# A change to a kernel

A Trainium2 kernel in raw Bass. Each change is traced through the code before it is run; then its result is given, and at the end why.

## The inputs

The reference program's inputs, by name, type and shape:

~~~text
x: float32 [4, 512, 256]
cond_1024: float32 [4, 256]
L0_cond_W_z: float32 [256, 256]
L0_cond_U_z: float32 [256, 256]
L0_cond_C_z: float32 [256, 256]
L0_cond_b_z: float32 [256]
L0_cond_W_r: float32 [256, 256]
L0_cond_U_r: float32 [256, 256]
L0_cond_C_r: float32 [256, 256]
L0_cond_b_r: float32 [256]
L0_cond_W: float32 [256, 256]
L0_cond_U: float32 [256, 256]
L0_cond_C: float32 [256, 256]
L0_cond_b: float32 [256]
L0_ffn_w_r: float32 [256, 1]
L0_ffn_b_r: float32 [1]
L0_ffn_W1: float32 [256, 1024]
L0_ffn_b1: float32 [1024]
L0_ffn_W2: float32 [1024, 256]
L0_ffn_b2: float32 [256]
L1_cond_gate_w: float32 [768, 4]
L1_cond_gate_b: float32 [4]
L1_cond_time_w: float32 [256, 8]
L1_cond_time_b: float32 [8]
L1_cond_ew1: float32 [4, 256, 1024]
L1_cond_eb1: float32 [4, 1024]
L1_cond_ew2: float32 [4, 1024, 256]
L1_cond_eb2: float32 [4, 256]
L1_cond_sw1: float32 [256, 1024]
L1_cond_sb1: float32 [1024]
L1_cond_sw2: float32 [1024, 256]
L1_cond_sb2: float32 [256]
L1_ffn_wg: float32 [64, 256]
L1_ffn_shared_w1: float32 [1536, 256]
L1_ffn_shared_w2: float32 [256, 768]
L1_ffn_expert_w1: float32 [64, 1536, 256]
L1_ffn_expert_w2: float32 [64, 256, 768]
~~~

## The kernel

This version passes the check below. Parts that the changes do not touch are left out, as marked.

~~~python
from contextlib import ExitStack
import numpy as np
import concourse.bass as bass
from concourse import mybir
F32 = mybir.dt.float32
BF16 = mybir.dt.bfloat16
F16 = mybir.dt.float16
F32R = mybir.dt.float32r
U32 = mybir.dt.uint32
ALU = mybir.AluOpType
ACT = mybir.ActivationFunctionType
AX = mybir.AxisListType
P = 128
B, S, D = 4, 512, 256
# ... lines 15 to 17 left out
KH = HID // P
# ... lines 19 to 21 left out
SPAN = 40
LAST = S // SPAN * SPAN
# ... lines 24 to 44 left out
def up_columns(bank, f, n):
    at = (1 + f % 2) * B * SPAN
    return bank[6 + f // 2 % 2][:, at:at + n]
def block_columns(bank, span, d, n):
    q = (span + 1) % 2 if span + 1 < S // SPAN else span % 2
    return bank[2 * d + q][:, SPAN * KD * B:SPAN * KD * B + n]
def program(nc, A, out):
    with ExitStack() as ctx:
        def sb(name, shape, dt=F32):
            return ctx.enter_context(nc.sbuf_tensor(name, shape, dt))
        def sem(name):
            return ctx.enter_context(nc.semaphore(name))
        bank = [ctx.enter_context(nc.psum_tensor(f"bank{i}", [P, 512], F32)) for i in range(8)]
# ... lines 58 to 60 left out
        ident = sb("ident", [P, P])
        ones = sb("ones", [P, P])
# ... lines 63 to 65 left out
        FF = KD * HID + KH * D
# ... lines 67 to 71 left out
        b1, b2 = sb("b1", [P, KH]), sb("b2", [P, KD])
        W1, W2 = cut(0, KD, HID), cut(KD * HID, KH, D)
        s_up, s_down = sem("ffn_up_loaded"), sem("ffn_down_loaded")
        def load_ffn_up(eng):
            eng.dma_start(b1[:], A["L0_ffn_b1"]).then_inc(s_up, 16)
# ... lines 77 to 88 left out
        def load_gate(eng, raw):
# ... lines 90 to 93 left out
            eng.dma_start(raw[:, 0:KD * HID].rearrange("p (k f) -> p k f", k=KD),
                          A["L1_cond_sw1"].rearrange("(k p) f -> p k f", p=P)).then_inc(s_shared, 16)
            eng.dma_start(raw[:, KD * HID:FF].rearrange("p (f d) -> p f d", f=KH),
# ... lines 97 to 108 left out
        with ExitStack() as weights:
            raw = weights.enter_context(nc.sbuf_tensor("raw", [P, FF], F32))
# ... lines 111 to 113 left out
            blk = early.enter_context(nc.sbuf_tensor("ffn_out", [P, KD, B, S], F32))
            w16_1 = [halves[:, q, 0:KD * HID].rearrange("p (k f) -> p k f", k=KD) for q in range(2)]
            w16_2 = [halves[:, q, KD * HID:FF].rearrange("p (f d) -> p f d", f=KH) for q in range(2)]
            WIDE = B * SPAN
            steps_at, hid16_at = KD * WIDE, 3 * KD * WIDE
            full_at, scale_at = hid16_at + KH * WIDE, hid16_at + (KH + FULLS) * WIDE
            h_steps = raw[:, steps_at:hid16_at].bitcast(F16).rearrange("p (x q t c) -> p x q t c", x=2, q=2, t=SPAN)
            hid16 = raw[:, hid16_at:full_at].bitcast(F16).rearrange("p (x u c) -> p x u c", x=2, u=KH)
            full16 = raw[:, full_at:scale_at].rearrange("p (u c) -> p u c", u=FULLS)
            fsc, silu_c = raw[:, scale_at:scale_at + 18], raw[:, scale_at + 18:scale_at + 18 + KD * B].rearrange("p (k b) -> p k b", k=KD)
            tail = S - LAST
            x_last = raw[:, scale_at + 32:scale_at + 32 + KD * B * tail].rearrange("p (k b t) -> p k b t", k=KD, b=B)
            ffn_sems = [sem(name) for name in ("ffn_hidden_pre", "ffn_hidden_done", "ffn_hidden_high", "ffn_hidden_low", "ffn_block_pre", "ffn_block_done")]
            under = (w16_1, w16_2, h_steps, hid16, full16, blk, x_last, fsc, silu_c, b1, b2)
            gru(nc, sem, A, bank, xT, hist, ident, ones, ones_bf, condT, slot_row, s_x, s_const,
# ... lines 129 to 133 left out
            last_under = (w16_1, w16_2, lambda x, k: h_steps[:, x, LAST // SPAN % 2, 0:tail, k * B:(k + 1) * B],
                          [[hid16[:, x, u, 0:n_last] for u in range(KH)] for x in range(2)],
                          [full16[:, u, 0:n_last] for u in range(FULLS)], blk, x_last, fsc, silu_c, b1, b2)
            dense(nc, sem, A, bank, xT, hist, ident, ones, ones_bf, wr_rep, br,
                  (gw, gb, tw, tb, eb1, eb2), raw, dense_w, parts, last_under, ffn_sems,
# ... lines 139 to 152 left out
                eng.dma_start(ring[u][:], A["ew"][u]).then_inc(s_ew[u], 16)
        def name_rows(pool, to, e, s):
            for c in range(2):
                nc.gpsimd.tensor_copy(to[c][:], tok[c][:, e:e + 1]).then_inc(s, 1)
            pool.wait_ge(s, e * 2 + 2)
        def gather(pool, e):
            u = e % GOT
            name_rows(pool, idx[u], e, s_idx)
            for c in range(2):
                nc.gpsimd.indirect_dma_start(
                    out=got[u][c][:], out_offset=None, in_=ctx_rows[:, :],
                    in_offset=bass.IndirectOffsetOnAxis(ap=idx[u][c][:, 0:1], axis=0)).then_inc(s_got[u], 16)
        base_sems = routing(nc, sem, A, bank, xT, hist, ident, ones, ones_bf, idle_rows, slot_row, (turn, sw1, sw2), s_wg, s_sw, load_experts, gather,
                tok, ctx_rows, out, s_base)
        ring += [sb(f"ring{u}", [P, WROW]) for u in range(AHEAD, RING)]
        experts(nc, sem, A, bank, ident, ring, s_ew, got, last_rows, s_got, gather, name_rows, out, s_base, xT, hist, base_sems)
def gru(nc, sem, A, bank, xT, hist, ident, ones, ones_bf, condT, slot_row, s_x, s_const, load_ffn_up, load_ffn_down, load_next,
        up_loaded, down_loaded, shared_loaded, raw, shared_parts, under, ffn_sems, wr, wr_rep, idle_rows):
    with ExitStack() as own:
        def t(name, shape, dt=F32):
            return own.enter_context(nc.sbuf_tensor(name, shape, dt))
        w16_1, w16_2, h_steps, hid16, full16, blk, x_last, fsc, silu_c, b1, b2 = under
        STARTS = tuple(range(0, S, SPAN))
        LENGTHS = tuple(min(SPAN, S - at) for at in STARTS)
        SPANS = len(STARTS)
        FINAL = SPANS - 1
        EARLY = 2 * SPAN
        C2 = KD * B
        TOP_EXP = STATE_EXP = 14
        EXP_BITS, BIAS, MANTISSA = 0x7f800000, 127, 23
        U = t("U", [P, GATES, KD, D])
        W = t("W", [P, GATES, KD, D])
        Us = t("Us", [P, GATES, 2, KD, D], F16)
        W_part = [t(f"W_part{p}", [P, GATES, KD, D], F32R) for p in range(2)]
        x_part = [t(f"in_part{p}", [P, KD, B, S], F32R) for p in range(2)]
        C = t("C", [P, GATES, KD, D])
        bias_rows = t("bias_rows", [GATES * KD, P])
        bias = t("bias", [P, GATES * KD])
        cond_bias = t("cond_bias", [P, GATES * KD, B])
        vb = t("vb", [P, GATES, KD, B])
        zeros = t("zeros", [P, 512], BF16)
        peak = t("peak", [P, GATES])
        peaks = t("peaks", [GATES, 5])
        scales = t("scales", [GATES, 3 * GATES])
        scale = t("scale", [P, 3 * GATES + 1])
        ring = t("ring", [P, 2 * SEG, C2])
        nz, keep, step_in = t("nz", [P, C2]), t("keep", [P, C2]), t("step_in", [P, C2])
# ... lines 200 to 206 stand in the diff
        rh_low, step_low = t("rh_low", [P, C2, 3], F16), t("step_low", [P, C2, 3], F16)
        r, nz_one = r_h[:, :, 1], nz[:]
        z, cand = z_cand[:, :, 1], z_cand[:, :, 2]
        s_w = [sem(f"input_weights_loaded{g}") for g in range(GATES)]
        s_cw = [sem(f"cond_weights_loaded{g}") for g in range(GATES)]
        s_ct, s_uw = sem("cond_loaded"), sem("recurrent_loaded")
        s_whi, s_wlo = sem("input_weights_high"), sem("input_weights_low")
        s_xhi, s_xlo = sem("inputs_high"), sem("inputs_low")
        s_uhi, s_ulo = sem("recurrent_high"), sem("recurrent_low")
        s_xe, s_id, s_cb = sem("early_inputs_loaded"), sem("identity_loaded"), sem("biases_loaded")
        s_v, s_vb = sem("cond_term_and_biases_turned"), sem("cond_term_scaled")
        s_bias = sem("biases_copied_and_added")
        s_set = sem("constants_set")
        s_peak, s_pt, s_sc = sem("peaks_found"), sem("scale_products"), sem("scale_chain")
        s_scale = sem("scale_spread")
        s_xw, s_first, s_seed = sem("input_product"), sem("first_span_seeded"), sem("span_seeded")
        s_hhi, s_hlo, s_h, s_hr = sem("h_hi"), sem("h_lo"), sem("h_full"), sem("h_beside_r")
        s_rp, s_zp, s_cp = sem("r_pre"), sem("z_pre"), sem("cand_pre")
        s_r, s_z, s_nz, s_c = sem("r_done"), sem("z_done"), sem("one_less_z_done"), sem("cand_done")
        s_rhhi, s_rhlo = sem("rh_hi"), sem("rh_lo")
        s_khi, s_klo, s_k = sem("keep_hi"), sem("keep_lo"), sem("keep_full")
        s_shi, s_slo, s_s = sem("step_hi"), sem("step_lo"), sem("step_full")
        s_zero = sem("factors_set")
        s_hist = sem("hist_copied")
        s_nhi, s_nlo = sem("shared_weights_high"), sem("shared_weights_low")
        s_tz = sem("z_turned")
        s_f1, s_f2, s_f3 = sem("ffn_peaks_found"), sem("ffn_peaks_moved"), sem("ffn_scale_chain")
        s_w16hi, s_w16lo = sem("ffn_weights_high"), sem("ffn_weights_low")
        s_fup, s_gelu, s_fhi, s_flo, s_fdn, s_blk = ffn_sems
        s_silu = sem("cond_silu")
        s_bx = sem("inputs_added_to_block")
        names = (("W_r", "U_r", "C_r", "b_r"), ("W_z", "U_z", "C_z", "b_z"), ("W", "U", "C", "b"))
        PART_OF = ((0, 1), (0,))
        GROUPS = GATES * KD
        TERMS = KD * len(MEET)
        FIRST_HIGH_AT, FIRST_LOW_AT = TERMS + B, (13, 17)
        HIGH_AT, LOW_AT = 4, (7, 8)
        WIDE = B * SPAN
        pre = [[bank[2 * g + q][:, 0:SPAN * C2].rearrange("p (t m b) -> p t m b", t=SPAN, m=KD) for q in range(2)] for g in range(GATES)]
        def product(span, n):
            v = bank[6 + n // GATES][:, n % GATES * WIDE:] if span == 0 else bank[6 + n % 2]
            return v[:, 0:B * LENGTHS[span]].rearrange("p (b t) -> p b t", b=B)
        def pre_of(g, q, jj):
            return pre[g][q][:, jj].rearrange("p m b -> p (m b)")
        def steps_of(v, span):
            return v[:, :, :, STARTS[span]:STARTS[span] + LENGTHS[span]]
        def place(j):
            return j // SPAN, j % SPAN
        def part_of(p, j):
            if j < 0:
                return h_steps[:, p, 1, SPAN - 1]
            return h_steps[:, p, j // SPAN % 2, j % SPAN]
        def columns(span):
# ... lines 260 to 265 stand in the diff
        def ffn_piece(i, n=None):
            c = i % PAIRS
            if i < PAIRS:
                a, z = (c * 2 * P, (c + 1) * 2 * P) if n is None else (c * 2 * P + n * 64, c * 2 * P + (n + 1) * 64)
                return W1_raw[:, :, a:z], w16_1[0][:, :, a:z], w16_1[1][:, :, a:z]
            if n is None:
                return [v[:, 2 * c:2 * c + 2] for v in (W2_raw, w16_2[0], w16_2[1])]
            return [v[:, 2 * c + n // 2, n % 2 * P:(n % 2 + 1) * P] for v in (W2_raw, w16_2[0], w16_2[1])]
        def shared_piece(i, a=0, z=CHUNK):
            return [v[:, i * CHUNK + a:i * CHUNK + z] for v in (raw, shared_parts[0], shared_parts[1])]
        FFN_HIGH_AT = ((0, 28), (0, 29), (0, 34), (0, 35), (0, 39), (1, 2), (1, 3), (1, 5))
        FFN_LOW_AT = [(0, at) for at in range(29, 40)] + [(1, at) for at in (0, 1, 2, 3, 4, 5, 6, 9, 10, 15, 16, 21, 22, 27, 27, 28, 28, 33, 33, 34, 35)]
        BUSY = (2, 3, 4, 5, 10, 11, 16, 17, 22, 23, 28, 29, 34, 35, 38, 39)
        BUSY_FINAL = (1, 2, 3, 4, 5, 6, 7, 8, 9, 10, 12, 13, 20, 25, 26)
        SHARED_HIGH_AT = [(span, SPAN - 1) for span in range(3, 11)]
        SHARED_LOW_AT = [(span, at) for span in range(4, 12) for at in range(LOWS)]
        GELU_AT = (10, 11, 16, 17, 22, 23, 28, 29)
        SPLIT_AT = ((11, 12), (13, 14), (17, 18), (19, 20), (23, 24), (25, 26), (29, 30), (31, 32))
        BLOCK_AT, CLEAR_AT = (2, 3), (34, 35)
        GELU_FINAL_AT = (3, 4, 6, 7, 9, 10, 12, 13)
        SPLIT_FINAL_AT = ((4, 5), (6, 7), (8, 9), (10, 11), (12, 13), (14, 15), (16, 17), (18, 19))
        BLOCK_FINAL_AT, CLEAR_FINAL_AT, BLOCK_LAST_AT = (1, 2), (5, 8), (25, 26)
        ADD_BLOCK_AT, ADD_STATE_AT = (36, 37), (38, 39)
        ADD_BLOCK_FINAL_AT, ADD_STATE_FINAL_AT = (20, 21), (22, 23)
        ADD_BLOCK_LAST_AT, ADD_STATE_LAST_AT, KEEP_LAST_AT = (27, 28), (29, 30), 20
        UP_TERMS = [(k, w, 0) for k in range(KD) for w in range(2)] + [(k, 0, 1) for k in range(KD)]
        DOWN_TERMS = [(f, d, i) for f in range(KH) for d in range(KD) for i in range(len(MEET))]
        BEHIND_R = {36: [(5, 0, 0), (5, 0, 1)], 37: [(5, 0, 2), (6, 0, 0)], 38: [(6, 0, 1), (6, 0, 2)], 39: [(7, 0, 0), (7, 0, 1)]}
        AT_END = [(5, 1, 2), (6, 1, 0), (6, 1, 1), (6, 1, 2), (7, 1, 0), (7, 1, 1), (7, 1, 2), (7, 0, 2)]
        LAST_OF = {5: (5, 0, 2), 6: (6, 0, 2), 7: (7, 0, 2)}
        IN_ORDER = DOWN_TERMS[:5 * TERMS] + [(5, 1, 0), (5, 1, 1)]
        def state_group_at(j):
            for g in range(S // SEG - 1):
                at = (g + 1) * SEG
                while at % SPAN in (BUSY if at < FINAL * SPAN else BUSY_FINAL):
                    at += 1
                assert at < (g + 2) * SEG
                if at == j:
                    return g
            return None
        def up_products(window, jj):
            if window == FINAL:
                return (range(4 * jj, 4 * jj + 2), range(4 * jj + 2, 4 * jj + 4)) if jj < 12 else ((), ())
            return (), range(2 * jj, 2 * jj + 2) if jj < 4 * TERMS else ()
        def down_products(window, jj):
            if window == FINAL:
                n = 4 * (jj - 12)
                return (DOWN_TERMS[n:n + 2], DOWN_TERMS[n + 2:n + 4]) if 12 <= jj < 24 else ((), ())
# ... lines 314 to 323 left out
        with nc.Block() as block:
# ... lines 325 to 343 left out
            def _(act):
# ... lines 345 to 348 left out
                act.dma_start(ident[:], A["ident"]).then_inc(s_id, 16)
# ... lines 350 to 367 left out
                def gelu(F):
# ... lines 369 to 373 left out
                    nc.scalar.activation(full16[:, F % FULLS, 0:n], up_columns(bank, f, n), ACT.Gelu,
                                         scale=fsc[:, 9:10], bias=b1[:, f:f + 1]).then_inc(s_gelu, 1)
# ... lines 376 to 383 left out
                def ffn_scalar(window, jj):
                    if (window, jj) == (FINAL, KEEP_LAST_AT):
                        nc.scalar.activation(x_last, xT[:, :, :, LAST:S], ACT.Copy)
                    if window == FINAL:
                        if jj in GELU_FINAL_AT:
                            gelu((window - 1) * KH + GELU_FINAL_AT.index(jj))
# ... lines 390 to 396 left out
                    else:
                        if window >= 1 and jj in GELU_AT:
                            gelu((window - 1) * KH + GELU_AT.index(jj))
# ... lines 400 to 404 left out
                    if (window, jj) in FFN_HIGH_AT:
                        i = FFN_HIGH_AT.index((window, jj))
# ... lines 407 to 411 left out
                    if (window, jj) in SHARED_HIGH_AT:
                        i = SHARED_HIGH_AT.index((window, jj))
# ... lines 414 to 455 left out
            def _(pool):
                nc.gpsimd.memset(zeros[:], 0.0).then_inc(s_set, 1)
                nc.gpsimd.memset(ones[:], 1.0).then_inc(s_set, 1)
# ... lines 459 to 463 left out
            def _(dve):
# ... lines 465 to 485 left out
                for g in range(GATES):
                    last = nc.vector.tensor_reduce(peak[:, g:g + 1], U[:, g].rearrange("p k e -> p (k e)"), AX.X, ALU.max,
# ... lines 488 to 492 left out
                nc.vector.tensor_copy(bias[:], bank[1][:, GATES * C2:GATES * C2 + GATES * KD]).then_inc(s_bias, 1)
                dve.wait_ge(s_bias, 1)
                nc.vector.tensor_tensor(cond_bias[:], bank[1][:, 0:GATES * C2].rearrange("p (n b) -> p n b", b=B),
                                        bias[:].unsqueeze(2).to_broadcast([P, GATES * KD, B]), ALU.add).then_inc(s_bias, 1)
                dve.wait_ge(s_pt, 1)
                nc.vector.tensor_reduce(peaks[:, 0:1], bank[5][0:GATES, 0:P], AX.X, ALU.max).then_inc(s_sc, 1)
                dve.wait_ge(s_sc, 1)
                nc.vector.tensor_scalar(peaks[:, 0:1], peaks[:, 0:1], 1e-20, None, ALU.max).then_inc(s_sc, 1)
                dve.wait_ge(s_sc, 2)
                bits = peaks[:].bitcast(U32)
                nc.vector.tensor_scalar(bits[:, 1:2], bits[:, 0:1], EXP_BITS, None, ALU.bitwise_and).then_inc(s_sc, 1)
                dve.wait_ge(s_sc, 3)
                for c, e in ((2, TOP_EXP), (3, TOP_EXP + STATE_EXP)):
                    nc.vector.tensor_scalar(bits[:, c:c + 1], bits[:, 1:2], -1.0, float((2 * BIAS + e) << MANTISSA),
                                            ALU.mult, ALU.add)
                nc.vector.tensor_scalar(bits[:, 4:5], bits[:, 1:2], float((TOP_EXP + STATE_EXP) << MANTISSA), None,
                                        ALU.subtract).then_inc(s_sc, 1)
                dve.wait_ge(s_sc, 4)
                dve.wait_ge(s_id, 16)
                for c in range(3):
                    last = nc.vector.tensor_scalar(scales[:, c * GATES:(c + 1) * GATES], ident[0:GATES, 0:GATES],
                                                   peaks[:, 2 + c:3 + c], None, ALU.mult)
                last.then_inc(s_sc, 1)
                low_weights(GATES - 1)
                dve.wait_ge(s_pt, 2)
                nc.vector.tensor_copy(scale[:, 0:2 * GATES], bank[3][:, 0:2 * GATES])
                nc.vector.tensor_copy(scale[:, 2 * GATES + 2:3 * GATES], bank[3][:, 2 * GATES + 2:3 * GATES])
                nc.vector.tensor_scalar(scale[:, 2 * GATES:2 * GATES + 2], bank[3][:, 2 * GATES:2 * GATES + 2], 0.5, None, ALU.mult)
                nc.vector.tensor_scalar(scale[:, 3 * GATES:], bank[3][:, 2 * GATES + 1:2 * GATES + 2], -0.5, None, ALU.mult).then_inc(s_scale, 2)
                dve.wait_ge(s_scale, 2)
                dve.wait_ge(s_bias, 2)
                nc.vector.tensor_tensor(vb[:].rearrange("p g m b -> p g (m b)"),
                                        cond_bias[:].rearrange("p (g m) b -> p g (m b)", g=GATES),
                                        scale[:, GATES:2 * GATES].unsqueeze(2).to_broadcast([P, GATES, C2]), ALU.mult).then_inc(s_vb, 1)
                def first_span(n):
                    g, m = n // KD, n % KD
                    dve.wait_ge(s_xw, (n // GATES + 1) * GATES)
                    nc.vector.scalar_tensor_tensor(out=pre[g][0][:, :, m, :].rearrange("p t b -> p b t"), in0=product(0, n),
                                                   scalar=scale[:, GATES + g:GATES + g + 1],
                                                   in1=vb[:, g, m].unsqueeze(2).to_broadcast([P, B, SPAN]),
                                                   op0=ALU.mult, op1=ALU.add).then_inc(s_first, 1)
                dve.wait_ge(s_vb, 1)
                for n in range(GROUPS):
                    first_span(n)
                def low_recurrent(g):
                    dve.wait_ge(s_uhi, g + 1)
                    nc.vector.scalar_tensor_tensor(out=Us[:, g, 1], in0=U[:, g], scalar=scale[:, g:g + 1], in1=Us[:, g, 0],
                                                   op0=ALU.mult, op1=ALU.subtract).then_inc(s_ulo, 1)
                for g in range(GATES - 1):
                    low_recurrent(g)
                def low_part(low, factors, high):
                    return nc.vector.tensor_tensor_scan(low[:].rearrange("p c s -> p (c s)"), factors[:].rearrange("p c s -> p (c s)"),
# ... lines 545 to 597 stand in the diff
                    n = columns(F // KH)
                    high, low, whole = hid16[:, 0, F % KH, 0:n], hid16[:, 1, F % KH, 0:n], full16[:, F % FULLS, 0:n]
                    if part == 0:
                        if F == 0:
                            dve.wait_ge(s_f3, 8)
                        dve.wait_ge(s_gelu, F + 1)
                        if F >= KH:
                            dve.wait_ge(s_fdn, F + 1 - KH)
                        nc.vector.tensor_scalar(high, whole, fsc[:, 13:14], None, ALU.mult).then_inc(s_fhi, 1)
                    else:
                        dve.wait_ge(s_fhi, F + 1)
                        nc.vector.scalar_tensor_tensor(out=low, in0=whole, scalar=fsc[:, 13:14], in1=high,
                                                       op0=ALU.mult, op1=ALU.subtract).then_inc(s_flo, 1)
                def add_to_block(span, d):
                    dve.wait_ge(s_blk, 2 * KD * span + d + 1)
                    v = steps_of(blk, span)[:, d]
                    nc.vector.tensor_tensor(v, v, steps_of(xT, span)[:, d], ALU.add).then_inc(s_bx, 1)
                def add_state(span, d):
                    dve.wait_ge(s_bx, span * KD + d + 1)
                    dve.wait_ge(s_hist, -(-(STARTS[span] + LENGTHS[span]) // SEG))
                    v = steps_of(xT, span)[:, d]
                    nc.vector.tensor_tensor(v, v, steps_of(hist, span)[:, d], ALU.add)
                def layer_sums(window, jj):
                    for d in range(KD):
                        if window == FINAL:
                            if jj == ADD_BLOCK_FINAL_AT[d]:
                                add_to_block(window - 2, d)
                            if jj == ADD_STATE_FINAL_AT[d]:
                                add_state(window - 2, d)
                            if jj == ADD_BLOCK_LAST_AT[d]:
                                add_to_block(window - 1, d)
                            if jj == ADD_STATE_LAST_AT[d]:
                                add_state(window - 1, d)
                        elif window >= 2:
                            if jj == ADD_BLOCK_AT[d]:
                                add_to_block(window - 2, d)
                            if jj == ADD_STATE_AT[d]:
                                add_state(window - 2, d)
                def ffn_vector(window, jj):
                    layer_sums(window, jj)
                    if window == 0:
                        scale_step(fsc.bitcast(U32), jj)
                    for f in range(KH):
                        for part in range(2):
                            if window == FINAL and jj == SPLIT_FINAL_AT[f][part]:
                                split_hidden((window - 1) * KH + f, part)
                            if 1 <= window < FINAL and jj == SPLIT_AT[f][part]:
# ... lines 645 to 653 left out
                    if (window, jj) in SHARED_LOW_AT:
                        i, n = SHARED_LOW_AT.index((window, jj)) // LOWS, SHARED_LOW_AT.index((window, jj)) % LOWS
# ... lines 656 to 667 left out
                for j in range(S):
# ... lines 669 to 708 left out
                    if span + 2 < SPANS and jj in lows:
                        dve.wait_ge(s_xhi, span + 2)
                        low_inputs(span + 2, (lows.index(jj),))
# ... lines 712 to 715 left out
            def _(pe):
# ... lines 717 to 744 left out
                for g in range(GATES):
                    pe.wait_ge(s_cw[g], 16)
                    for m in range(KD):
                        at = (g * KD + m) * B
                        for k in range(KD):
                            last = nc.tensor.matmul(bank[1][:, at:at + B], C[:, g, k, m * P:(m + 1) * P], condT[:, k],
                                                    start=(k == 0), stop=(k == KD - 1), skip_group_check=True)
# ... lines 752 to 754 left out
                nc.tensor.matmul(bank[1][:, GATES * C2:GATES * C2 + GATES * KD], bias_rows[:], ident[0:GATES * KD, 0:GATES * KD],
                                 start=True, stop=True, skip_group_check=True).then_inc(s_v, 1)
# ... lines 757 to 759 left out
                def recur(g, q, jj, x, part):
                    for m in range(KD):
                        for k in range(KD):
                            for p in PART_OF[part]:
                                last = nc.tensor.matmul(pre[g][q][:, jj, m, :], Us[:, g, p, k, m * P:(m + 1) * P],
                                                        x[part][:, k * B:(k + 1) * B],
                                                        start=False, stop=False, skip_group_check=True)
                    return last
                def ffn_up(window, n):
# ... lines 769 to 775 left out
                    last = nc.tensor.matmul(up_columns(bank, f, columns(span)), w16_1[w][:, k, f * P:(f + 1) * P],
                                            h_steps[:, x, span % 2, 0:LENGTHS[span], k * B:(k + 1) * B],
                                            start=(i == 0 and window == FINAL), stop=(i == TERMS - 1), skip_group_check=True)
                    if i == TERMS - 1:
                        last.then_inc(s_fup, 1)
                def ffn_down(window, f, d, i):
# ... lines 782 to 789 left out
                    last = nc.tensor.matmul(block_columns(bank, span, d, columns(span)), w16_2[w][:, f, d * P:(d + 1) * P],
                                            hid16[:, x, F % KH, 0:columns(span)],
                                            start=False, stop=False, skip_group_check=True)
# ... lines 793 to 804 left out
                nc.tensor.transpose(bank[5][0:GATES, 0:P], peak[:], ident[:]).then_inc(s_pt, 1)
                pe.wait_ge(s_sc, 5)
                nc.tensor.matmul(bank[3][:, 0:3 * GATES], ones[0:GATES, :], scales[:], start=True, stop=True).then_inc(s_pt, 1)
                pe.wait_ge(s_vb, 1)
                pe.wait_ge(s_scale, 2)
                clear(1)
                pe.wait_ge(s_first, GROUPS)
                for s_ in (s_rp, s_zp, s_cp):
                    pe.sem_inc(s_, 1)
                for span in range(SPANS):
                    q = span % 2
                    ahead = list(input_product(span + 1)) if span + 1 < SPANS else []
                    for jj in range(LENGTHS[span]):
                        m = STARTS[span] + jj + 1
                        if m == 2:
                            pe.wait_ge(s_ulo, 1)
                        if m > 1:
                            pe.wait_ge(s_shi, m)
                            recur(0, q, jj, step, 0)
                            pe.wait_ge(s_slo, m)
                            recur(0, q, jj, step, 1).then_inc(s_rp, 1)
                        if m == 2:
                            pe.wait_ge(s_ulo, 2)
                        if m > 1:
                            state = [part_of(p, STARTS[span] + jj - 1) for p in range(2)]
                            pe.wait_ge(s_hhi, m)
                            recur(1, q, jj, state, 0)
                            pe.wait_ge(s_hlo, m)
                            recur(1, q, jj, state, 1).then_inc(s_zp, 1)
                        (up_beside_z, up_later), (down_beside_z, down_later) = up_products(span, jj), down_products(span, jj)
                        if jj < len(ahead):
                            if jj == 0:
                                pe.wait_ge(s_xlo, (span + 1) * KD)
                            ahead[jj]()
                        if span:
                            for n in up_beside_z:
                                ffn_up(span, n)
                            if down_beside_z and span < FINAL:
                                pe.wait_ge(s_r, m)
                            for f, d, i in down_beside_z:
                                ffn_down(span, f, d, i)
                        if m == 2:
                            pe.wait_ge(s_ulo, 3)
                        if m > 1:
                            pe.wait_ge(s_rhhi, m)
                            recur(2, q, jj, reset, 0)
                            pe.wait_ge(s_rhlo, m)
                            recur(2, q, jj, reset, 1).then_inc(s_cp, 1)
                        if span:
                            for n in up_later:
                                ffn_up(span, n)
                            if down_later and span < FINAL:
# ... lines 857 to 862 stand in the diff
                                pe.wait_ge(s_seed, (span + 1) * GROUPS * B)
                            pe.wait_ge(s_khi, m)
                            recur(0, nq, njj, kept, 0)
                            pe.wait_ge(s_klo, m)
# ... lines 867 to 880 stand in the diff
            return own.enter_context(nc.sbuf_tensor(name, shape, dt))
        gw, gb, tw, tb, b1, b2 = context
        w16_1, w16_2, h16, hid16, full16, blk, x_last, fsc, silu_c, fb1, fb2 = under
        UP = KD * HID
        PIECES = raw.shape[1] // S
        w1 = [[v[:, 0:UP].rearrange("p (k f) -> p k f", k=KD) for v in q] for q in parts]
        w2 = [[v[:, UP:].rearrange("p (f d) -> p f d", f=KH) for v in q] for q in parts]
        ws = work[:, 0:S]
        mask = work[:, S:2 * S].bitcast(U32)
        ge = work[:, 2 * S:4 * S].bitcast(BF16).rearrange("p (j t) -> p j t", t=S)
        xs = [t(f"x_part{p}", [P, KD, B, S], F32R) for p in range(2)]
        hid = [t(f"hid_part{p}", [P, KH, S], F32R) for p in range(2)]
        full = t("hid_full", [P, 2, S])
        tmp = t("tmp", [P, KD, S])
        wcol = t("wcol", [P, S // P])
        sums = t("sums", [P, 3, KD, B])
        gate_in = t("gate_in", [P, 3, KD, B])
        mod = t("mod", [B, 2 * NE0])
        lg = t("lg", [B, 3, NE0])
        sm = t("sm", [B, 8])
        score = t("score", [B, 8])
        top = t("top", [B, 8])
        idx = t("idx", [B, 8], U32)
        idxf = t("idxf", [B, TOP0])
        wk = t("wk", [B, TOP0])
        off = t("off", [B, TOP0, 2])
        ck = t("ck", [B, TOP0, 3])
        ckd = t("ckd", [B, B, TOP0, 3])
        coef = t("coef", [P, B, TOP0, 3])
        s_tup, s_tf, s_thi, s_tlo, s_tdn, s_tblk = ffn_sems
        s_sp, s_s = sem("scores_pre"), sem("scores_done")
        s_tp, s_t = sem("scores_turned"), sem("score_cols")
        s_ge, s_cnt, s_m = sem("compared"), sem("counted"), sem("mask_done")
        s_bx, s_y = sem("last_sums"), sem("layer0_done")
        s_ew = [sem(f"expert_loaded{k}") for k in range(TOP0)]
        s_g = sem("gate_chain")
        s_gin, s_gp, s_ex = sem("gate_in_done"), sem("gate_pre"), sem("gate_exp")
        s_idx, s_ckd, s_cf = sem("experts_chosen"), sem("coef_rows"), sem("coef_spread")
        s_coef = sem("coef_done")
        s_xhi, s_xlo = sem("x_high"), sem("x_low")
        s_whi, s_wlo = sem("weights_high"), sem("weights_low")
        s_fp, s_f, s_flo = sem("hidden_pre"), sem("hidden_done"), sem("hidden_low")
        s_dp, s_d = sem("block_pre"), sem("block_done")
        s_add = sem("block_added")
        GATE_STEPS = 6
        up = (bank[2], bank[3], bank[4], bank[7])
        CHOSEN = B
        at, n_last, tail_up, tail_acc = last_span
        before = S // SPAN * KH
# ... lines 930 to 933 left out
        with nc.Block() as block:
            @block.sync
            def _(sp):
                sp.wait_ge(s_idx, 1)
                for n in range(B * TOP0):
# ... lines 939 to 945 left out
                    sp.dma_start(raw[:, 0:UP].rearrange("p (k f) -> p k f", k=KD),
                                 A["L1_cond_ew1"][one].rearrange("o (k p) f -> p (o k) f", p=P)).then_inc(s_ew[k], 16)
                    sp.dma_start(raw[:, UP:].rearrange("p (f d) -> p f d", f=KH),
                                 A["L1_cond_ew2"][one].rearrange("o (f p) d -> p (o f) d", p=P)).then_inc(s_ew[k], 16)
                    sp.dma_start(b1[:, u], A["L1_cond_eb1"][one].rearrange("o p f -> p (o f)")).then_inc(s_ew[k], 16)
# ... lines 951 to 954 left out
            def _(pe):
# ... lines 956 to 961 left out
                def turn_scores(b):
                    pe.wait_ge(s_s, b + 1)
                    for j in range(S // P):
                        last = nc.tensor.transpose(bank[1][:, j * P:(j + 1) * P], ws[:, j * P:(j + 1) * P], ident[:])
# ... lines 966 to 971 left out
                def tail_up_tile(f):
                    if f >= 4:
                        pe.wait_ge(s_tf, before + f - 3)
                    for i in range(KD * len(MEET)):
                        k, (w, x) = i // len(MEET), MEET[i % len(MEET)]
                        last = nc.tensor.matmul(tail_up(f), w16_1[w][:, k, f * P:(f + 1) * P], h16(x, k),
                                                start=(i == 0), stop=(i == KD * len(MEET) - 1), skip_group_check=True)
                    last.then_inc(s_tup, 1)
                def tail_down(f):
                    pe.wait_ge(s_tlo, before + f + 1)
                    for d in range(KD):
                        for w, x in MEET:
                            last = nc.tensor.matmul(tail_acc(d), w16_2[w][:, f, d * P:(d + 1) * P], hid16[x][f],
                                                    start=(f == 0 and w == 0 and x == 0), stop=(f == KH - 1 and x == 1),
                                                    skip_group_check=True)
# ... lines 987 to 1014 left out
                def gate():
# ... lines 1016 to 1018 left out
                    nc.tensor.matmul(bank[1][0:B, 0:2 * NE0], ones[0:1, 0:B], tb[:], start=False, stop=True).then_inc(s_gp, 1)
# ... lines 1020 to 1022 left out
                    nc.tensor.matmul(bank[0][0:B, 0:NE0], ones[0:1, 0:B], gb[:], start=False, stop=True).then_inc(s_gp, 1)
# ... lines 1024 to 1050 left out
                nc.tensor.matmul(bank[1][:, 0:B * TOP0 * 3], ones[0:B, :],
# ... lines 1052 to 1063 left out
            def _(act):
# ... lines 1065 to 1088 left out
                def split(b, k):
                    act.wait_ge(s_ew[k], b * 64 + 64)
                    for i in range(PIECES):
                        piece = slice(i * S, (i + 1) * S)
                        nc.scalar.activation(parts[place(k)][0][:, piece], raw[:, piece], ACT.Copy).then_inc(s_whi, 1)
# ... lines 1094 to 1107 left out
                for b in range(B):
                    for f in range(KH):
                        hidden(b, f, b1[:, 0])
# ... lines 1111 to 1132 left out
                for n in range(B * TOP0):
                    b, k = n // TOP0, n % TOP0
                    m = CHOSEN + n
                    for f in range(KH):
                        hidden(m, f, b1[:, 1 + k])
# ... lines 1138 to 1144 left out
            def _(dve):
# ... lines 1146 to 1190 left out
                dve.wait_ge(s_tblk, S // SPAN * 2 * KD)
# ... lines 1192 to 1196 left out
                def split(b, k):
                    for i in range(PIECES):
                        piece = slice(i * S, (i + 1) * S)
                        dve.wait_ge(s_whi, expert(b, k) * PIECES + (i + 1))
                        nc.vector.tensor_tensor(parts[place(k)][1][:, piece], raw[:, piece],
# ... lines 1202 to 1225 left out
                for f in range(KH):
# ... lines 1227 to 1232 left out
                    if f in (4, 5, 6):
                        a, z = REGIONS[f - 4]
                        last = nc.vector.tensor_reduce(sums[:, f - 4], xT[:, :, :, a:z], AX.X, ALU.add)
# ... lines 1236 to 1250 left out
                nc.vector.tensor_reduce(sm[:, 0:1], lg[:, 1], AX.X, ALU.max, negate=True).then_inc(s_g, 1)
# ... lines 1252 to 1258 left out
                chain(nc.vector.tensor_reduce(sm[:, 3:4], top[:, 0:TOP0], AX.X, ALU.add))
# ... lines 1260 to 1269 left out
                for b in range(B):
                    last = nc.vector.tensor_scalar(ckd[:, b].rearrange("q k r -> q (k r)"),
                                                   ck[:].rearrange("q k r -> q (k r)"), ident[0:B, b:b + 1], None, ALU.mult)
# ... lines 1273 to 1296 left out
def routing(nc, sem, A, bank, xT, hist, ident, ones, ones_bf, idle_rows, slot_row, weights, s_wg, s_w, load_next, gather, tok, ctx_rows, out, s_out):
    with ExitStack() as own:
        def t(name, shape, dt=F32):
            return own.enter_context(nc.sbuf_tensor(name, shape, dt))
# ... lines 1301 to 1316 left out
        before = t("before", [P, 1])
# ... lines 1318 to 1341 left out
        with nc.Block() as block:
# ... lines 1343 to 1364 left out
            def _(pe):
                pe.wait_ge(s_wg, 16)
                for i in range(TILES):
# ... lines 1368 to 1371 left out
                    for k in range(KD):
                        last = nc.tensor.matmul(bank[i % 4][:, k * P:k * P + P + NE], hist[:, k, b, o:o + P], turn[:, k],
                                                start=(k == 0), stop=(k == KD - 1), skip_group_check=True)
                    last.then_inc(s_rt, 1)
                def turn_base(b):
                    pe.wait_ge(s_sum, b + 1)
                    for j in range(BT):
                        for k in range(KD):
                            last = nc.tensor.transpose(down[j // 2][:, (j % 2) * D + k * P:(j % 2) * D + (k + 1) * P],
                                                       xT[:, k, b, j * P:(j + 1) * P], ident[:])
# ... lines 1382 to 1384 left out
                for b in range(B):
                    pe.wait_ge(s_xlo, b + 1)
                    for f in range(KF):
# ... lines 1388 to 1401 left out
                        if b == B - 1 and f == 2:
                            pe.wait_ge(s_ot, 1)
                            nc.tensor.transpose(bank[6][:, 0:P], order[:, 1, 0:P], ident[:])
                            nc.tensor.transpose(bank[7][0:CAP - P, 0:P], order[:, 1, P:CAP], ident[:]).then_inc(s_ot, 1)
                    for d in range(KD):
# ... lines 1407 to 1414 left out
                        if b == 0 and d == 0:
                            pe.wait_ge(s_dense, GROUPS)
                            for j in range(HALF):
                                last = nc.tensor.transpose(bank[6 + j // 4][:, (j % 4) * P:(j % 4 + 1) * P],
                                                           left[:, 2 * j:2 * j + 2].rearrange("p h e -> p (h e)"), ident[:])
# ... lines 1420 to 1503 left out
            def _(dve):
# ... lines 1505 to 1512 left out
                for g in range(GROUPS):
                    dve.wait_ge(s_rc, (g + 1) * GT)
                    logits = rows[:, of[g], P:P + NE]
                    chain(nc.vector.tensor_reduce(st[:, 0, of[g]], logits, AX.X, ALU.max))
                    nc.vector.tensor_tensor(left[:, of[g]], logits, spread(0, g), ALU.subtract).then_inc(s_lg, 1)
                for g in range(GROUPS):
                    dve.wait_ge(s_ex, g + 1)
                    chain(nc.vector.tensor_reduce(st[:, 1, of[g]], gates[:, of[g]], AX.X, ALU.add))
# ... lines 1521 to 1528 left out
                    nc.vector.tensor_reduce(st[:, 0, of[g]], top8[:, of[g]], AX.X, ALU.add)
# ... lines 1530 to 1539 left out
                chain(nc.vector.tensor_tensor_scan(cum[:], ones[:, 0:1].to_broadcast([P, TH]), maskT, 0.0, ALU.mult, ALU.add))
# ... lines 1541 to 1565 left out
def experts(nc, sem, A, bank, ident, ring, s_w, got, last_rows, s_got, gather, name_rows, out, s_base, xT, hist, base_sems):
# ... lines 1567 to 1570 left out
    with ExitStack() as own:
        def t(name, shape, dt=F32):
            return own.enter_context(nc.sbuf_tensor(name, shape, dt))
# ... lines 1574 to 1597 left out
        with nc.Block() as block:
# ... lines 1599 to 1634 left out
            def _(pe):
                def turn_in(e):
                    pe.wait_ge(s_got[e % GOT], (e // GOT + 1) * 32)
                    for k in range(KD):
                        last = nc.tensor.transpose(turned_in[e % 2][:, k], got[e % GOT][0][:, k * (P + NE):k * (P + NE) + P], ident[:])
                    last.then_inc(s_tin, 1)
                def turn_base(h):
# ... lines 1642 to 1645 left out
                    for j in range(2 * h, 2 * h + 2):
                        for k in range(KD):
                            last = nc.tensor.transpose(bank[7][:, j % 2 * D + k * P:j % 2 * D + (k + 1) * P],
                                                       xT[:, k, B - 1, j * P:(j + 1) * P], ident[:])
                    last.then_inc(s_bt, 1)
                def turn_out(e):
                    pe.wait_ge(s_ye, e + 1)
                    pe.wait_ge(s_xe, NE)
                    for c, (a, z) in enumerate(CAPS):
                        for k in range(KD):
                            last = nc.tensor.transpose(turned_out[e % 2][c][:, k * P:(k + 1) * P], ye[e % 2][:, k, a:z], ident[:])
# ... lines 1657 to 1750 left out
def _layout(inputs):
# ... lines 1752 to 1767 left out
    a["ident"] = np.eye(P, dtype=np.float32)
# ... lines 1769 to 1784 left out
~~~

## The check

Each version is built for the chip and then run in the instruction-level simulator with its race detector on. The run must end, and the outputs must be finite and agree with the reference within bounds. A version can fail by a data race, a semaphore race, a deadlock, NaN or inf, wrong values, a read of memory that it has not written, or a refusal by the build. The simulator fills memory that was never written with NaN and refuses most reads of bytes that still belong to an earlier tile.

## Change 1, to the kernel above

~~~diff
--- before.py
+++ after.py
@@ -200,7 +200,7 @@
         keep_part = t("keep_part", [P, 2, C2], F16)
         tz, lift = t("tz", [P, C2]), t("lift", [P, 1])
         half_c, turn_c = t("half_c", [P, KD, B]), t("turn_c", [P, KD, B])
-        peak4, peak3 = t("peak4", [P, 3, 4]), t("peak3", [P, 3])
+        peak4, peak3 = t("peak4", [P, 3, 8]), t("peak3", [P, 3])
         fpeak, fdiag = t("fpeak", [3, 1]), t("fdiag", [3, 3])
         r_h, z_cand = t("r_h", [P, C2, 3]), t("z_cand", [P, C2, 3])
         rh_high, step_high = t("rh_high", [P, C2, 3], F16), t("step_high", [P, C2, 3], F16)
@@ -260,6 +260,8 @@
             return B * LENGTHS[span]
         CHUNK, LOWS = 512, 4
         LOW = CHUNK // LOWS
+        HALF_CHUNK = CHUNK // 2
+        W2_PEAKS_AT = (11, 12, 14, 15, 16, 18, 19, 20)
         PAIRS = KH // 2
         W1_raw = raw[:, 0:KD * HID].rearrange("p (k f) -> p k f", k=KD)
         W2_raw = raw[:, KD * HID:].rearrange("p (f d) -> p f d", f=KH)
@@ -545,53 +547,53 @@
                                                         high[:].rearrange("p c s -> p (c s)"), 0.0, ALU.mult, ALU.subtract)
                 def peak_of(v, c, n):
                     dve.wait_ge(v[0], v[1])
-                    nc.vector.tensor_reduce(peak4[:, c, n:n + 1], raw[:, (c * 4 + n) * CHUNK:(c * 4 + n + 1) * CHUNK], AX.X, ALU.max,
+                    nc.vector.tensor_reduce(peak4[:, c, n:n + 1], raw[:, (c * 8 + n) * HALF_CHUNK:(c * 8 + n + 1) * HALF_CHUNK], AX.X, ALU.max,
                                             apply_absolute_value=True).then_inc(s_f1, 1)
                 def scale_step(bits, jj):
-                    if 3 <= jj < 7:
+                    if 3 <= jj < 11:
                         peak_of(up_loaded, 0, jj - 3)
-                    if jj == 7:
-                        nc.vector.tensor_reduce(peak4[:, 2], b1[:].rearrange("p (n a) -> p n a", n=4), AX.X, ALU.max,
+                    if jj == 2:
+                        nc.vector.tensor_reduce(peak4[:, 2], b1[:].rearrange("p (n a) -> p n a", n=8), AX.X, ALU.max,
                                                 apply_absolute_value=True).then_inc(s_f1, 1)
-                    if jj in (11, 12, 14, 15):
-                        peak_of(down_loaded, 1, (11, 12, 14, 15).index(jj))
-                    if jj == 16:
-                        dve.wait_ge(s_f1, 9)
+                    if jj in W2_PEAKS_AT:
+                        peak_of(down_loaded, 1, W2_PEAKS_AT.index(jj))
+                    if jj == 21:
+                        dve.wait_ge(s_f1, 17)
                         nc.vector.tensor_reduce(peak3[:], peak4[:], AX.X, ALU.max).then_inc(s_f1, 1)
-                    if jj == 18:
+                    if jj == 22:
                         dve.wait_ge(s_f2, 1)
                         nc.vector.tensor_reduce(fpeak[:], bank[5][0:3, SPAN * C2:SPAN * C2 + P], AX.X, ALU.max).then_inc(s_f3, 1)
                         dve.wait_ge(s_f3, 1)
                         nc.vector.tensor_scalar(fpeak[:], fpeak[:], 1e-20, None, ALU.max).then_inc(s_f1, 1)
-                    if jj == 19:
-                        dve.wait_ge(s_f1, 11)
+                    if jj == 23:
+                        dve.wait_ge(s_f1, 19)
                         nc.vector.tensor_scalar(fdiag[:], ident[0:3, 0:3], fpeak[:, 0:1], None, ALU.mult).then_inc(s_f1, 1)
-                    if jj == 22:
+                    if jj == 24:
                         dve.wait_ge(s_f2, 2)
                         nc.vector.tensor_copy(fsc[:, 0:3], bank[5][:, SPAN * C2 + P:SPAN * C2 + P + 3]).then_inc(s_f3, 1)
-                    if jj == 23:
+                    if jj == 25:
                         dve.wait_ge(s_f3, 2)
                         nc.vector.tensor_scalar(bits[:, 3:6], bits[:, 0:3], EXP_BITS, None, ALU.bitwise_and).then_inc(s_f3, 1)
-                    if jj == 24:
+                    if jj == 26:
                         dve.wait_ge(s_f3, 3)
                         nc.vector.tensor_scalar(bits[:, 6:8], bits[:, 3:5], -1.0, float((2 * BIAS + TOP_EXP) << MANTISSA),
                                                 ALU.mult, ALU.add).then_inc(s_f3, 1)
                         nc.vector.tensor_scalar(bits[:, 9:10], bits[:, 3:4], float((TOP_EXP + STATE_EXP) << MANTISSA), None,
                                                 ALU.subtract)
-                    if jj == 25:
+                    if jj == 27:
                         nc.vector.tensor_scalar(bits[:, 16:17], bits[:, 4:5], float(TOP_EXP << MANTISSA), None, ALU.subtract)
                         nc.vector.scalar_tensor_tensor(out=fsc[:, 11:12], in0=fsc[:, 3:4], scalar=float(D), in1=fsc[:, 5:6],
                                                        op0=ALU.mult, op1=ALU.add).then_inc(s_f3, 1)
-                    if jj == 26:
+                    if jj == 28:
                         dve.wait_ge(s_f3, 5)
                         nc.vector.tensor_scalar(bits[:, 12:13], bits[:, 11:12], EXP_BITS, None, ALU.bitwise_and).then_inc(s_f3, 1)
-                    if jj == 27:
+                    if jj == 29:
                         dve.wait_ge(s_f3, 6)
                         nc.vector.tensor_scalar(bits[:, 13:14], bits[:, 12:13], -1.0, float((2 * BIAS + TOP_EXP - 1) << MANTISSA),
                                                 ALU.mult, ALU.add)
                         nc.vector.tensor_scalar(bits[:, 15:16], bits[:, 12:13], float((TOP_EXP - 1) << MANTISSA), None,
                                                 ALU.subtract).then_inc(s_f3, 1)
-                    if jj == 28:
+                    if jj == 30:
                         dve.wait_ge(s_f3, 7)
                         nc.vector.tensor_tensor(fsc[:, 17:18], fsc[:, 15:16], fsc[:, 16:17], ALU.mult).then_inc(s_f3, 1)
                 def split_hidden(F, part):
@@ -857,6 +859,14 @@
                                 pe.wait_ge(s_tz, m)
                             for f, d, i in down_later:
                                 ffn_down(span, f, d, i)
+                        if span == 0 and jj == 22:
+                            pe.wait_ge(s_f1, 18)
+                            nc.tensor.matmul(bank[5][0:3, SPAN * C2:SPAN * C2 + P], peak3[:], ident[:], start=False, stop=False,
+                                             skip_group_check=True).then_inc(s_f2, 1)
+                        if span == 0 and jj == 24:
+                            pe.wait_ge(s_f1, 20)
+                            nc.tensor.matmul(bank[5][:, SPAN * C2 + P:SPAN * C2 + P + 3], ones[0:3, :], fdiag[:], start=False, stop=False,
+                                             skip_group_check=True).then_inc(s_f2, 1)
                         nq, njj = (q, jj + 1) if jj < LENGTHS[span] - 1 else (1 - q, 0)
                         if 1 < m < S:
                             if njj == 0:
@@ -867,14 +877,6 @@
                             recur(0, nq, njj, kept, 1)
                         if m == S:
                             keep_busy(nc, bank[5], ones_bf, idle_rows[:], 4)
-                        if span == 0 and jj == 17:
-                            pe.wait_ge(s_f1, 10)
-                            nc.tensor.matmul(bank[5][0:3, SPAN * C2:SPAN * C2 + P], peak3[:], ident[:], start=False, stop=False,
-                                             skip_group_check=True).then_inc(s_f2, 1)
-                        if span == 0 and jj == 20:
-                            pe.wait_ge(s_f1, 12)
-                            nc.tensor.matmul(bank[5][:, SPAN * C2 + P:SPAN * C2 + P + 3], ones[0:3, :], fdiag[:], start=False, stop=False,
-                                             skip_group_check=True).then_inc(s_f2, 1)
 def dense(nc, sem, A, bank, xT, hist, ident, ones, ones_bf, wr_rep, br, context, raw, work, parts, under, ffn_sems, last_span, s_gate, load_next, idle_rows):
     with ExitStack() as own:
         def t(name, shape, dt=F32):
~~~

### Trace

1. The hunks in order.
 - `peak4` grows from [P,3,4] to [P,3,8], 48 bytes more per partition.
 - `HALF_CHUNK = 256` and `W2_PEAKS_AT`, eight positions, are added.
 - `peak_of` reads 256 columns of `raw` instead of 512 and indexes `c * 8 + n`.
 - `scale_step`: the W1 peaks run at jj 3..10. The `b1` reduction moves from jj 7 to jj 2. The W2 peaks run at eight positions and the chain at 21..30, with new `s_f1` thresholds.
 - PE: the two bank 5 matmuls move from jj 17 and 20, after the kept products, to jj 22 and 24, before them. Their thresholds become 18 and 20.

2. Shapes of the peaks. The tables use KH as 8 (eight entries in `SPLIT_AT`, f up to 7 in `LAST_OF`). So HID = 1024, and with KD = 2, `FF` = 2048 + 2048 = 4096. For c = 0: n = 0 reads raw 0:256, n = 3 reads 768:1024, n = 7 reads 1792:2048, which ends W1. For c = 1: n = 0 reads 2048:2304 and n = 7 reads 3840:4096. All columns are covered once. `b1` is [P,8], so `n=8` gives [P,8,1], reduced to `peak4[:, 2]` of [P,8]. All are fp32 SBUF operands on VectorE. `peak3` takes [P,3,8] to [P,3], and all 24 columns have been written by then. The shapes hold.

3. Counts on `s_f1`. jj 2 gives 1. jj 3..10 give 2..9. The eight down peaks give 10..17, the last at jj 20. jj 21 waits for 17 and raises 18. PE waits for 18. jj 22 raises 19, jj 23 waits for 19 and raises 20, and PE waits for 20. Every increment comes from DVE in its own order. The counts agree.

4. Counts on `s_f3`. jj 22 gives 1, waited on in the same block; jj 24 gives 2; jj 25 waits 2 and gives 3; jj 26 waits 3 and gives 4; jj 27 gives 5; jj 28 waits 5 and gives 6; jj 29 waits 6 and gives 7; jj 30 waits 7 and gives 8. The positions 26 and 27 for `bits[:, 6:8]` and `fsc[:, 11:12]` keep the old order. jj 27 reads `fsc[:, 3:4]` and `fsc[:, 5:6]`, written at jj 25 and covered by the wait for 3 at jj 26. The first FFN high piece sits at (0, 28), after the scale of jj 26. `split_hidden` with F = 0 waits for 8 in window 1. These hold.

5. Could the moved PE matmuls and the DVE waits form a cycle? PE at jj 22 has m = 23. Before its matmul it needs `s_shi`, `s_slo`, `s_hhi`, `s_hlo`, `s_rhhi` and `s_rhlo` at 23. After it come the kept products with `s_khi`. DVE waits for `s_f2` 1 in its own jj 22. If `ffn_vector` runs after the low part of rh, PE reaches the matmul and DVE is freed. If it runs before that, both stop. The DVE loop body at lines 669 to 708 and the lines 712 to 715 are left out, so the place of the call is not printed. Putting the matmuls ahead of the `s_khi` wait is what a call between rh and keep would need. No cycle is shown by the printed lines; it stays a residual risk.

6. Bank 5 with the later times. `pre[2][1]` is bank 5, columns 0:320, and the scratch is 320:448 and 448:451. During span 0 the recurrences use q = 0, for g = 2 bank 4. The span 1 seeds for g = 2 depend on products n = 4 and 5. With six terms per product, their last matmuls are at jj 29 and 35. PE reaches jj 29 only past step factors (`s_shi` 30) that DVE makes after its jj 24 copy. The copy at jj 24 waits for `s_f2` 2. DVE's read at jj 22 waits for `s_f2` 1, and PE's second write at jj 24 waits for `s_f1` 20, raised after that read through the jj 22 waits on `s_f3` 1. No collision of bank 5 follows; the flags stay `start=False` at the same columns.

7. Who writes `b1` before the jj 2 read? `load_ffn_up` does `eng.dma_start(b1[:], A["L0_ffn_b1"]).then_inc(s_up, 16)`. The only printed DVE wait tied to that load is in `peak_of`: `dve.wait_ge(v[0], v[1])` with `up_loaded`, first called under `if 3 <= jj < 11:`. In the old order, jj 3 waited and jj 7 read `b1`, so the read was covered. In the new order, DVE reaches jj 2, runs `if jj == 2: nc.vector.tensor_reduce(peak4[:, 2], b1[:]...)` with no wait inside the block, and only at jj 3 waits on `up_loaded`.

8. Could another wait cover it? Before jj 2 the printed DVE waits are on `s_bias`, `s_pt`, `s_sc`, `s_id`, `s_scale`, `s_vb`, `s_xw` and `s_uhi`: constants, products and recurrent weights. In window 0, `layer_sums` adds nothing, since it acts only for window >= 2. None carries the completion of the `b1` DMA. An order of issue would not help either: the Trainium skill, DMA: Bandwidth & Descriptors, states that only the full semaphore increment says the data has landed, and that completion is not FIFO per issuing engine. The recurrence semaphores of steps 1 and 2 come from compute engines and say nothing of `s_up`. So a DMA write of `b1` and a VectorE read of it have no order between them.

9. What shows first? The missing order exists on every schedule, because jj 2 always precedes jj 3 on DVE's queue. If the DMA has in fact landed, the values are right, yet the detector sees an unordered pair. If it has not, the read also meets unwritten bytes, which would appear as a read of unwritten memory. The issue time of `load_ffn_up` is in left-out lines, so that variant is possible but not certain.

10. Weighing. Tiling, counts, `s_f3` chain and bank 5 close. The placement of `ffn_vector` leaves a small deadlock risk. The `b1` read at jj 2, ahead of the first `up_loaded` wait, is certain and met earliest. The forecast is a data race on `b1` between its load and the reduction, with an unwritten read as the second possibility.

Verdict before the run: it fails with a data race (chance of passing: 8 in 100).

### Result

The version failed with a data race.

~~~text
RaceCondition: Single-core race (core 0)
READ(b1) without proper synchronization with prior op WRITE(b1) that updates ffn_up_loaded to 16, but this READ only waited on ffn_up_loaded >= 0. The prior op is SDMA packets on HWDGE queue of SP (qSPDynamicHW) engines 0,1,2,3,4,5,6,7,8,9,10,11,12,13,14,15 (#9 on engine 0).
Prior Instruction I-61 :  SP DMACopy out=[dt.float32@b1_set:[[8, 128], [1, 8]]] in=[dt.float32@in_L0_ffn_b1_set:[[8, 128], [1, 8]]] queue=qSPDynamicHW mode=Copy oob_is_err=True cce_op=AluOpType.bypass single_packet=False ant_dge_precooked=True  update:S[ffn_up_loaded]+=16
Current Instruction I-5702 : DVE TensorReduce out=[dt.float32@peak4_set+16:[[24, 128], [1, 8]]] in=[dt.float32@b1_set:[[8, 128], [1, 8], [1, 1]]] op=AluOpType.max axis=AxisListType.X apply_absolute_value=True  update:S[ffn_peaks_found]++1
~~~

## Trying a fix

Step 7 found this fault. I-5702 is the `b1` reduction of `if jj == 2:`; its `ffn_up_loaded >= 0` means no wait, while SP's I-61 posts 16. At jj 3 the reduction follows the existing `up_loaded` wait without adding a wait to jj 2.

~~~diff
--- before.py
+++ after.py
@@ -553,5 +553,5 @@
                     if 3 <= jj < 11:
                         peak_of(up_loaded, 0, jj - 3)
-                    if jj == 2:
+                    if jj == 3:
                         nc.vector.tensor_reduce(peak4[:, 2], b1[:].rearrange("p (n a) -> p n a", n=8), AX.X, ALU.max,
                                                 apply_absolute_value=True).then_inc(s_f1, 1)
~~~

At jj 3 `peak_of` waits on `up_loaded` before the `b1` reduction on the same queue, as the passing kernel did for jj 7. `s_f1` reaches 2 at jj 3, still 9 at jj 10 and 17 at jj 20, so every threshold stands. No wait or byte is added. The remaining risk is that the race hid a deadlock around the moved matmuls at jj 22 and 24, since the call place of `ffn_vector` is not printed. Chance of passing: 87 in 100.

The patched version passed the check.

The run confirms that the moved read closes the race and that the matmuls at jj 22 and 24 do not deadlock in the simulator; the patched version was not run on a chip. The patch cures the fault with no added wait. The lines that give `up_loaded` its semaphore and count are left out, so that the wait at jj 3 covers the `b1` load rests on those lines and on the passing run. It gives up the separate step 2 for the `b1` reduction, which now shares jj 3 with the first W1 peak. A wait on `up_loaded` inside the jj 2 block is another place, untested.

## Why change 1 failed

The rule comes from the Trainium skill, DMA: Bandwidth & Descriptors: data is known to have landed only at the full completion increment. Before the change, the waits in `peak_of` at jj 3 to 6 stood ahead of the `b1` read at jj 7 on VectorE. A chip has no such order at jj 2 either, so a late load could give a stale bias peak and a wrong scale.

The trace in hindsight. Steps 7 and 8 decided it, and they hold. Step 8 leaned on the printed waits while the start of the DVE loop is left out; the message's `>= 0` confirms that no left-out wait covers the load. Step 5 left open a cycle around the moved matmuls, while step 6 found no collision in bank 5. The patched version keeps those matmuls at jj 22 and 24 and passes, so in the simulator neither the cycle nor a bank 5 fault occurs. The unwritten read of step 9 did not show as a separate result.

To carry over. When a read of DMA-loaded data moves earlier in a per-step schedule, find the wait that covered it at the old position and check that this wait still comes before it, or that another wait, on the same engine or through a chain of semaphores from another, orders the full completion of the load before the read.
